# A change to a kernel

A Trainium2 kernel in raw Bass. Each change is traced through the code before it is run; then its result is given, and at the end why.

## The inputs

The reference program's inputs, by name, type and shape:

~~~text
L0_attn_x: float32 [1, 4096, 256]
L0_attn_Wqkv_w: float32 [256, 768]
L0_attn_Wqkv_b: float32 [768]
L0_attn_out_w: float32 [256, 256]
L0_attn_out_b: float32 [256]
L0_attn_W_static: float32 [16, 16, 16]
L0_attn_Lambda_raw: float32 [16, 16, 16]
L0_attn_Gamma: float32 [16, 16, 16]
L0_attn_gate_w1: float32 [256, 128]
L0_attn_gate_b1: float32 [128]
L0_attn_gate_w2: float32 [128, 16]
L0_attn_gate_b2: float32 [16]
L0_ffn_weight: float32 [256, 256]
L0_ffn_bias: float32 [256]
~~~

## The kernel

This version passes the check below. Parts that the changes do not touch are left out, as marked.

~~~python
import struct
from contextlib import ExitStack
import concourse.bass as bass
from concourse import mybir
F32 = mybir.dt.float32
BF16 = mybir.dt.bfloat16
F16 = mybir.dt.float16
I32 = mybir.dt.int32
ALU = mybir.AluOpType
ACT = mybir.ActivationFunctionType
AX = mybir.AxisListType
P = 128
T, D, H = 4096, 256, 16
HD = D // H
CH = 512
NCH = T // CH
TPC = CH // P
# ... lines 18 to 41 left out
EPS = 1e-5
# ... lines 43 to 73 left out
STATES = 4
# ... lines 75 to 79 left out
GATES_AT, PREFETCH_AT, PREFETCHED = 126, 130, 2
# ... lines 81 to 130 left out
def recurrence_steps(last):
    period = LAST_PERIOD if last else PERIOD
    moves, slots = {}, {}
    def add(at, t, *step):
        at.setdefault(max(t, 0), []).append(step)
    for B in range(N_BATCHES):
        t = period * B + SLOT_AT
        if B % 2 == 1:
            add(slots, t, "burst", 0, B // 2)
        for k in range(BATCH):
            if not (last and B + 2 >= N_BATCHES):
                at, when = (slots, t) if B % 2 == 1 else (moves, t + 1 + k)
                add(at, when, "scale", 0, BATCH * (B + 2) + k)
            if not (last and B + 3 >= N_BATCHES):
                add(moves, t + V_AFTER + k, "v_load", 0, BATCH * (B + 3) + k)
        if not (last and B + 1 >= N_BATCHES):
            add(slots, t, "scan", 0, B + 1)
    if last:
        add(moves, GATES_AT, "gate_sums", 0, 0)
        add(moves, GATES_AT + 1, "gate_exp", 0, 0)
        add(moves, GATES_AT + 2, "gate_inverse", 0, 0)
        for n in range(PREFETCHED):
            add(moves, PREFETCH_AT, "prefetch", 0, n)
    for b in range(1, N_SWEEPS + (0 if last else 1)):
        add(moves, period * (SWEEP_BATCHES * b - 5) + SLOT_AT + KQ_AFTER, "kq_load", 0, b)
        add(slots, period * (SWEEP_BATCHES * b - 3) + SLOT_AT + LAG_AFTER, "lag", 0, b)
# ... lines 157 to 264 left out
    found, before = {}, dict(tail)
# ... lines 266 to 303 left out
def preln_attention_ffn_kernel(nc, x, wqkv, bqkv, out_w, out_b, w_static, lam, gamma, gate_w1,
                               gate_b1, gate_w2, gate_b2, ffn_wt, ffn_b, out):
    ctx = ExitStack()
    with ctx:
        def sb(name, shape, dt=F32, where=ctx):
            return where.enter_context(nc.sbuf_tensor(name, shape, dt))
        def sem(name):
            return ctx.enter_context(nc.semaphore(name))
# ... lines 312 to 329 left out
        outw_sb = sb("outw_sb", [P, HALF, D])
        outb_sb = sb("outb_sb", [P, D])
        ffnb_sb = sb("ffnb_sb", [P, HALF])
        wq = sb("wq", [P, HALF, D], BF16)
        w_step = sb("w_step", [P, 1])
        neg_half = sb("neg_half", [P, TPC])
        weights_loaded, first_weights = sem("weights_loaded"), sem("first_weights")
        beats = sem("beats")
        credits = {}
        def free_sem(name, credit):
            s = sem(name)
            credits[name] = (s, credit)
            return s
        x_loaded = [sem(f"x_loaded{k}") for k in range(2)]
        stored = [free_sem(f"stored{k}", STORES_PER_CHUNK) for k in range(2)]
        stats_done, mv_done, rstd_done = sem("stats_done"), sem("mv_done"), sem("rstd_done")
        var_done, var2 = sem("var_done"), sem("var2")
        xn_ready = free_sem("xn_ready", 2)
        xnt_ready = free_sem("xnt_ready", 4)
        xnt_evac, xnt_high = free_sem("xnt_evac", 2), sem("xnt_high")
        squared, peak_found, peaks_summed, unit_ready = sem("squared"), sem("peak_found"), sem("peaks_summed"), sem("unit_ready")
        w_high, w_split = sem("w_high"), sem("w_split")
        proj_ready = free_sem("proj_ready", 2 * UNITS_PER_CHUNK)
        proj_evac = free_sem("proj_evac", UNITS_PER_CHUNK)
        high_done, low_done = sem("high_done"), sem("low_done")
        sides_made, bounds_ready, scales_ready = sem("sides_made"), sem("bounds_ready"), sem("scales_ready")
        shift_rows_ready = sem("shift_rows_ready")
        begun = sem("begun")
        vrow_ready, vrow_evac = sem("vrow_ready"), free_sem("vrow_evac", 2)
        z_ready, z_evac = free_sem("z_ready", 2), free_sem("z_evac", 1)
        dve_setup, act_setup, pool_setup = sem("dve_setup"), sem("act_setup"), sem("pool_setup")
        gate_chain, gate_exp = sem("gate_chain"), sem("gate_exp")
        vaug_ready = sem("vaug_ready")
        k_early_loaded = sem("k_early_loaded")
        loaded = {name: sem(f"{name}_loaded") for name in LOADS}
        max_ready, max_done = sem("max_ready"), free_sem("max_done", M_BANKS // SIDES)
        folded, shift_turned, shift_high = sem("folded"), sem("shift_turned"), sem("shift_high")
        shift_loaded = [free_sem(f"shift_loaded{k}", SHIFTED) for k in range(2)]
        scores_ready, exp_done = sem("scores_ready"), free_sem("exp_done", GH * TILES)
        values_done = free_sem("values_done", P_SLOTS)
        out_evacuated, out_turned = free_sem("out_evacuated", 1), free_sem("out_turned", 2)
        denom_ready, ones_ready = sem("denom_ready"), sem("ones_ready")
        y_stored = [free_sem(f"y_stored{k}", 16) for k in range(2)]
        turn_emptied, burst_emptied = free_sem("turn_emptied", TURN_CREDIT), free_sem("burst_emptied", N_BURSTS)
        kq_loaded = [sem(f"kq_loaded{k}") for k in range(2)]
        vexp_loaded = [sem(f"vexp_loaded{k}") for k in range(RING)]
        vch_loaded = sem("vch_loaded")
        u_made, u_scaled, pair_made, quad_scaled = sem("u_made"), sem("u_scaled"), sem("pair_made"), sem("quad_scaled")
        sums_made, scanned = free_sem("sums_made", 2), sem("scanned")
        carried, weighed = free_sem("carried", HALF * HD // BATCH), free_sem("weighed", 2 * BATCH)
        lag_products, lag_ready = sem("lag_products"), free_sem("lag_ready", 1)
        lag_emptied = free_sem("lag_emptied", STEP_LAGS)
        lag_weighted = free_sem("lag_weighted", 1)
        middle_scaled, middle_made = sem("middle_scaled"), free_sem("middle_made", 1)
        weights_peak = sem("weights_peak")
        gains_ready, weights_made = sem("gains_ready"), sem("weights_made")
        burst_done = free_sem("burst_done", 2)
        stp_stored = [free_sem(f"stp_stored{k}", 16) for k in range(2)]
        soft_loaded = [sem(f"soft_loaded{k}") for k in range(2)]
        x_again = [sem(f"x_again{k}") for k in range(2)]
        stp_turned, diff_made, diff_weighted = free_sem("stp_turned", 2), free_sem("diff_made", 2), sem("diff_weighted")
# ... lines 391 to 396 stand in the diff
        scaled, exponent_done, magic_done = sem("scaled"), sem("exponent_done"), sem("magic_done")
        shifted, rounded, r_turned = sem("shifted"), free_sem("rounded", 2), free_sem("r_turned", 2)
        rt_evac, ffn_ready = free_sem("rt_evac", 2), free_sem("ffn_ready", 2)
        ffn_biased, ffn_turned, out_made = free_sem("ffn_biased", 2), free_sem("ffn_turned", 2), free_sem("out_made", 2)
        out_stored = [free_sem(f"out_stored{k}", 16) for k in range(2)]
        early = ctx.enter_context(ExitStack())
        Q_st = sb("Q_st", [P, NCH, PAIRS, CH], F16, where=early)
        K_first = sb("K_first", [P, PAIRS, FIRST * CH], F16, where=early)
        decay_x = sb("decay_x", [P, HALF * SWEEP_BATCHES, BATCH * (BLOCKS + 1)], where=early)
        sum_e = sb("sum_e", [P, HALF, HD, PLACES, VW], where=early)
        lag_sum = sb("lag_sum", [P, HALF, P], where=early)
        pmax = sb("pmax", [P, 2, GH * TPC, NCH], where=early)
        neg_max = sb("neg_max", [P, 2, GH * TPC], where=early)
        soft = sum_e[:, :, :, :, :].rearrange("p f c e v -> p (f c e v)").rearrange("p (k j n) -> p k j n", k=2, j=TPC)
        spare = decay_x[:, :, :].rearrange("p s x -> p (s x)")
        stp = spare[:, 0:2 * HALF * CH].rearrange("p (k f t) -> p k f t", k=2, f=HALF)
        xres = spare[:, 2 * HALF * CH:2 * HALF * CH + 2 * TPC * D].rearrange("p (k j n) -> p k j n", k=2, j=TPC)
        alpha = z
        x_rows = x.rearrange("(n b p e) d -> p n b (e d)", p=P, b=2, e=PLACES)
        soft_rows = y_soft.rearrange("(n b p e) v -> p n b (e v)", p=P, b=2, e=PLACES)
        def load_mixed(sp, n):
            sp.dma_start(soft[:, n % 2], soft_rows[:, ORDER[n]:ORDER[n] + 1]).then_inc(soft_loaded[n % 2], 16)
            sp.dma_start(stp[:, n % 2], y_stp_t[:, :, PAD + ORDER[n] * CH:PAD + (ORDER[n] + 1) * CH]
                         .rearrange("f p t -> p f t")).then_inc(soft_loaded[n % 2], 16)
        def load_residual(sp, n):
            sp.dma_start(xres[:, n % 2], x_rows[:, ORDER[n]:ORDER[n] + 1]).then_inc(x_again[n % 2], 16)
        pro = ExitStack()
        with pro:
            mask_qk = sb("mask_qk", [P, P], BF16, where=pro)
            mask_kq = sb("mask_kq", [P, P], BF16, where=pro)
            wqkv_sb = sb("wqkv_sb", [P, HALF, 3 * D], where=pro)
            bqkv_sb = sb("bqkv_sb", [P, 6], where=pro)
            w1_sb = sb("w1_sb", [P, HALF, GATE], where=pro)
            b1_sb = sb("b1_sb", [P, 1], where=pro)
            w2_sb = sb("w2_sb", [P, H], where=pro)
            lam_sb = sb("lam_sb", [P, HALF * HD], where=pro)
            gamma_sb = sb("gamma_sb", [P, HALF * HD], where=pro)
            wst_sb = sb("wst_sb", [P, HALF * HD], where=pro)
            ffnw_sb = sb("ffnw_sb", [P, HALF * D], where=pro)
            wtmp = sb("wtmp", [P, 3, HALF * D], where=pro)
            wsmall = sb("wsmall", [P, 8], where=pro)
            w_square = sb("w_square", [P, HALF, 2 * D], where=pro)
            ones = sb("ones", [P, 2], where=pro)
            bounds = sb("bounds", [P, 4], where=pro)
            quarter = sb("quarter", [P, HALF], where=pro)
            ratio = sb("ratio", [P, HALF], where=pro)
            chan_scale = sb("chan_scale", [P, 4], where=pro)
            chan_bias = sb("chan_bias", [P, 4], where=pro)
            xin = sb("xin", [P, 2, TPC, D], where=pro)
            xn = sb("xn", [P, 2, TPC, D], where=pro)
            stats = sb("stats", [P, TPC, 6], where=pro)
            mv = sb("mv", [P, TPC, 2], where=pro)
            rstd = sb("rstd", [P, TPC], where=pro)
            var_eps = sb("var_eps", [P, TPC], where=pro)
            xn_t = sb("xn_t", [P, 2, 2, HALF, CH], F16, where=pro)
            w_parts = sb("w_parts", [P, 2, HALF, 3 * D], F16, where=pro)
            w1_parts = sb("w1_parts", [P, 2, HALF, GATE], F16, where=pro)
            w_peak = sb("w_peak", [P, 2], where=pro)
            every = sb("every", [P, P], where=pro)
            ffn_peaks = sb("ffn_peaks", [P, P], where=pro)
            w_unit = sb("w_unit", [P, 4], where=pro)
# ... lines 458 to 463 left out
            with nc.Block() as block:
# ... lines 465 to 536 left out
                def _(pool):
                    def power(c1):
                        pool.wait_ge(var_done, c1)
                        pool.tensor_tensor(rstd[:, :], var_eps[:, :], neg_half[:, :], ALU.pow).then_inc(rstd_done, 1)
# ... lines 541 to 551 left out
                    power(1)
# ... lines 553 to 571 left out
                    power(2)
# ... lines 573 to 583 left out
                    for c1 in range(3, NCH + 1):
                        low_half(c1 - 3)
                        power(c1)
# ... lines 587 to 695 left out
                def _(act):
# ... lines 697 to 710 left out
                    def columns(it, par):
# ... lines 712 to 749 left out
                    columns(0, 0)
# ... lines 751 to 756 left out
                    for it in range(NCH // 2 - 1):
                        for par in range(2):
                            products(it, par)
                            columns(it + par, 1 - par)
                            rows_and_logits(it, par)
                    products(NCH // 2 - 1, 0)
                    columns(NCH // 2 - 1, 1)
# ... lines 764 to 771 left out
                def _(dve):
                    def moments(it, par):
# ... lines 774 to 785 left out
                        dve.tensor_scalar(var_eps[:, :], mv[:, :, 1], EPS, None, ALU.add).then_inc(var_done, 1)
                    def normalise(it, par):
# ... lines 788 to 816 left out
                    normalise(0, 0)
# ... lines 818 to 832 left out
                    dve.scalar_tensor_tensor(out=bounds[:, :],
                                             in0=PS[:, 7, 0:8].rearrange("p (u e) -> p u e", e=2)[:, :, 0],
                                             scalar=float(D), in1=bounds[:, :], op0=ALU.mult, op1=ALU.add)\
# ... lines 836 to 860 left out
                    normalise(0, 1)
# ... lines 862 to 873 left out
                    def set_decays():
                        dve.wait_ge(act_setup, 1)
                        link(dve.tensor_scalar(lam_sb[:, :], lam_sb[:, :], 1.0, None, ALU.add))
                        link(dve.reciprocal(lam_sb[:, :], lam_sb[:, :]))
                        link(dve.tensor_scalar(decay[:, 0], lam_sb[:, :], -1.0, 1.0, ALU.mult, ALU.add))
# ... lines 879 to 897 left out
                    def set_ffn():
# ... lines 899 to 908 left out
                        link(dve.scalar_tensor_tensor(out=wtmp[:, 2], in0=wtmp[:, 0], scalar=-FP8_MAX, in1=wtmp[:, 1],
                                                      op0=ALU.max, op1=ALU.add))
# ... lines 911 to 921 left out
                    for it in range(NCH // 2 - 2):
                        for par in range(2):
# ... lines 924 to 930 left out
                            normalise(it + 1, par)
                            if it == 0 and par == 1:
                                set_ffn()
                    for c in range(NCH - 4, NCH):
                        early_pairs = EARLY_PAIRS.get(c, 0)
                        if NCH - 4 < c < NCH - 1:
# ... lines 937 to 939 left out
                            normalise((c + 1) // 2, (c + 1) % 2)
# ... lines 941 to 949 left out
        with att:
# ... lines 951 to 969 left out
            with nc.Block() as block:
                @block.sync
                def _(sp):
# ... lines 973 to 1012 left out
                    def walk(group, steps, turns, turns_before, last):
                        for step in steps:
# ... lines 1015 to 1050 left out
                            elif kind == "prefetch":
# ... lines 1052 to 1056 left out
                                load_residual(sp, s)
# ... lines 1058 to 1076 left out
                def _(pool):
                    def columns(B):
# ... lines 1079 to 1098 left out
                    def block_sums(g, B):
                        n1 = g * N_BATCHES + B + 1
                        own = sums[:, B % 2]
                        for k in range(0, BATCH, 2):
                            slot = BATCH * (B % 2) + k
                            pool.wait_ge(u_scaled, g * UNITS + BATCH * B + k + 2)
                            pool.tensor_tensor(pairs[:, B % 2, k:k + 2], pairs[:, B % 2, k:k + 2],
                                               v_exp[:, slot:slot + 2, 1:CH:2], ALU.add).then_inc(pair_made, 1)
                        pool.wait_ge(carried, n1)
                        pool.sem_inc(beats, 1)
                        pool.tensor_copy(own[:, :, 0], carry[:, columns(B)]).then_inc(sums_made, 1)
                        pool.wait_ge(pair_made, n1 * 2)
                        pool.sem_inc(beats, 1)
                        pool.tensor_tensor(own[:, :, 1:], pairs[:, B % 2, :, 0:PAIR:2],
                                           decay[:, 1, columns(B)].unsqueeze(2).broadcast_to([P, BATCH, BLOCKS]), ALU.mult)\
                            .then_inc(quad_scaled, 1)
                        pool.wait_ge(quad_scaled, n1)
                        pool.tensor_tensor(own[:, :, 1:], own[:, :, 1:], pairs[:, B % 2, :, 1:PAIR:2], ALU.add)\
                            .then_inc(sums_made, 1)
                    def weigh(g, B):
                        n1 = g * N_BATCHES + B + 1
                        own = odd[:, B % 2]
                        whole, middle = own[:, :, 0:2 * BLOCKS:2], own[:, :, 1:2 * BLOCKS:2]
                        pool.wait_ge(scanned, n1)
                        pool.sem_inc(beats, 1)
                        pool.tensor_copy(carry[:, columns(B)], own[:, :, 2 * BLOCKS]).then_inc(carried, 1)
                        pool.tensor_tensor(middle, whole,
                                           decay[:, 1, columns(B)].unsqueeze(2).broadcast_to([P, BATCH, BLOCKS]), ALU.mult)\
                            .then_inc(middle_scaled, 1)
                        pool.wait_ge(middle_scaled, n1)
                        pool.tensor_tensor(middle, middle, pairs[:, B % 2, :, 0:PAIR:2], ALU.add).then_inc(middle_made, 1)
# ... lines 1130 to 1132 left out
                        for k in range(BATCH):
                            pool.tensor_tensor(state[:, B % STATES, k].rearrange("p (c e) -> p c e", e=PLACES),
                                               own[:, k, 0:PAIR + 1].unsqueeze(2).broadcast_to([P, PAIR + 1, PLACES]), q,
                                               ALU.mult).then_inc(weighed, 1)
                    def group_batches(g, last):
                        for B in range(N_BATCHES):
                            b = B // SWEEP_BATCHES + 1
                            more_lags = not (last and b >= N_SWEEPS)
                            weigh(g, B)
# ... lines 1142 to 1163 left out
                def _(pe):
# ... lines 1165 to 1241 left out
                    def burst(g, n, bank):
# ... lines 1243 to 1257 left out
                        for k in range(BATCH):
                            for e, q in groups:
                                own = state[:, (2 * n + q) % STATES, k]
                                mm = pe.matmul(rows(e, q), sum_e[:, half, first + q * BATCH + k, e, :],
                                               own[:, 1 + e:1 + e + PLACES * (PAIR - 1) + 1:PLACES],
# ... lines 1263 to 1300 left out
                def _(act):
                    def walk(group, steps):
                        for step in steps:
# ... lines 1304 to 1311 left out
                            elif kind == "scale":
                                col = (s // SWEEP % HALF) * HD + s % SWEEP
                                B = s // BATCH
# ... lines 1315 to 1340 left out
                def _(dve):
                    def walk(group, steps):
                        for step in steps:
# ... lines 1344 to 1346 left out
                                pair, side, j, blk, width = max_item(s, n)
                                item = MAX_AT[s] + n
                                if n % SIDES == 0:
                                    continue
                                bank = S_BANKS + item // SIDES * SIDES % M_BANKS
                                dve.wait_ge(max_ready, g * N_MAX + item + 1)
                                dve.tensor_reduce(pmax[:, s % 2, pair * TPC + j:GH * TPC:PAIRS * TPC, blk],
                                                  PS[:, bank:bank + SIDES, 0:width], AX.X, ALU.max).then_inc(max_done, 1)
                            elif kind == "fold":
                                dve.wait_ge(max_done, g * (N_MAX // SIDES) + (MAX_AT[s] + MAXES[s] + M_BANKS) // SIDES)
                                dve.tensor_reduce(neg_max[:, s % 2, :], pmax[:, s % 2, :, 0:ORDER[s] + 1], AX.X, ALU.max,
                                                  negate=True).then_inc(folded, 1)
                            elif kind == "shift_split":
                                dve.wait_ge(shift_turned, g * NCH + s + 1)
                                dve.wait_ge(shift_loaded[s % 2], g * (SHIFTED * NCH // 2) + SHIFTED * (s // 2 + 1))
                                turned = PS[0:GH * TPC, step[3], 0:P]
                                dve.tensor_scalar(shift[:, s % 2, 0, :], turned, 1.0 / SHIFT_UNIT, None, ALU.mult)\
                                    .then_inc(shift_high, 1)
                                dve.wait_ge(shift_high, g * NCH + s + 1)
                                dve.scalar_tensor_tensor(out=shift[:, s % 2, 1, :], in0=turned, scalar=1.0 / SHIFT_UNIT,
                                                         in1=shift[:, s % 2, 0, :], op0=ALU.mult, op1=ALU.subtract)\
                                    .then_inc(turn_emptied, 1)
                            elif kind == "out_norm":
                                dve.wait_ge(out_turned, g * NCH + s + 3)
                                dve.wait_ge(y_stored[s % 2], g * (16 * NCH // 2) + 16 * (s // 2) + 16)
                                totals = PS[:, step[3], :].rearrange("p (j h v) -> p j h v", j=TPC, h=GH)
                                dve.reciprocal(rden[:, s % 2], totals[:, :, :, HD]).then_inc(denom_ready, 1)
                                dve.wait_ge(denom_ready, g * NCH + s + 1)
                                dve.tensor_tensor(y_sb[:, s % 2].rearrange("p j (h v) -> p j h v", h=GH),
                                                  totals[:, :, :, 0:HD],
                                                  rden[:, s % 2].unsqueeze(3).broadcast_to([P, TPC, GH, HD]), ALU.mult)\
                                    .then_inc(turn_emptied, 1)
                            elif kind == "gate_sums":
                                dve.tensor_tensor(z[:, :, :], z[:, :, :], b2_sb[:, :].unsqueeze(1).broadcast_to([P, NT, H]), ALU.add)\
                                    .then_inc(gate_chain, 1)
                            elif kind == "gate_inverse":
                                dve.wait_ge(gate_exp, 1)
                                dve.tensor_scalar(alpha[:, :, :], alpha[:, :, :], 1.0, None, ALU.add).then_inc(gate_chain, 1)
                                dve.wait_ge(gate_chain, 2)
                                dve.reciprocal(alpha[:, :, :], alpha[:, :, :]).then_inc(gate_chain, 1)
                            elif kind == "scan":
                                dve.wait_ge(sums_made, g * (2 * N_BATCHES) + 2 * s + 4)
                                dve.wait_ge(weighed, g * UNITS + BATCH * s + BATCH)
                                dve.wait_ge(carried, g * N_BATCHES + s - 1 + HALF * HD // BATCH)
                                dve.tensor_tensor_scan(odd[:, s % 2].rearrange("p u (x e) -> p (u x) e", e=2)[:, :, 0],
                                                       decay_x[:, s % (HALF * SWEEP_BATCHES), :],
                                                       sums[:, s % 2].rearrange("p u x -> p (u x)"), 0.0, ALU.mult, ALU.add)\
                                    .then_inc(scanned, 1)
                    dve.sem_inc(begun, 1)
                    dve.memset(PS[:, O_BANK, :], 0.0).then_inc(ones_ready, 1)
                    walk(0, FIRST_STEPS)
                    for group in range(NG):
                        walk(group, STEPS[group])
        fin = ExitStack()
        with fin:
            x1 = sb("x1", [P, NT, D], where=fin)
            xn2 = sb("xn2", [P, NT, D], where=fin)
            xb = sb("xb", [P, 2, TPC, D], where=fin)
            diff = sb("diff", [P, 2, TPC, D], where=fin)
            y = sb("y", [P, 2, TPC, D], where=fin)
# ... lines 1407 to 1412 stand in the diff
            nmr = sb("nmr2", [P, 2 * TPC], where=fin)
            amax = sb("amax", [P, NCH], where=fin)
            small = sb("small", [P, 8], where=fin)
            trial = sb("trial", [P, TPC], where=fin)
            peaks = sb("peaks", [P, P], where=fin)
            scl = sb("scl", [P, 2, TPC * D], where=fin)
            magic = sb("magic", [P, 2, TPC * D], where=fin)
            moved = sb("moved", [P, 2, TPC * D], where=fin)
            r_bf = sb("r_bf", [P, 2, TPC, D], BF16, where=fin)
            r_t = sb("r_t", [P, 2, HALF, CH], BF16, where=fin)
            ffn_t = sb("ffn_t", [P, 2, HALF, CH], BF16, where=fin)
            o_f = sb("o_f", [P, 2, TPC, D], where=fin)
            out_rows = out.rearrange("(n b p e) d -> p n b (e d)", p=P, b=2, e=PLACES)
            def tiles(it, par):
                return bass.ds(it * (2 * TPC) + par * TPC, TPC)
            def unrolled(*stages):
                for k in range(NCH + max(lag for lag, _ in stages)):
                    for lag, stage in stages:
                        if 0 <= k - lag < NCH:
                            stage((k - lag) // 2, (k - lag) % 2)
            def pipeline(engine, *stages):
                depth = max(lag for lag, _ in stages)
                peeled = depth + depth % 2
                def step(it, par, whole):
                    for lag, stage in stages:
                        if whole or 0 <= it * 2 + par - lag < NCH:
                            stage(it + (par - lag) // 2, (par - lag) % 2)
                for k in range(peeled):
                    step(k // 2, k % 2, False)
                with engine.Fori(peeled // 2, NCH // 2) as it:
                    step(it, 0, True)
                    step(it, 1, True)
                for k in range(NCH, NCH + depth):
                    step(k // 2, k % 2, False)
            with nc.Block() as block:
                @block.sync
                def _(sp):
                    for n in range(PREFETCHED, NCH):
# ... lines 1451 to 1458 stand in the diff
                    for par in range(2):
                        sp.wait_ge(out_stored[par], 16 * (NCH // 2 + 1))
                @block.gpsimd
                def _(pool):
                    def weigh(it, par):
                        pool.wait_ge(gate_chain, 3)
                        pool.wait_ge(diff_made, it * 2 + par + 3)
                        pool.tensor_tensor(diff[:, par].rearrange("p j (h v) -> p j h v", h=H),
                                           diff[:, par].rearrange("p j (h v) -> p j h v", h=H),
                                           alpha[:, ORDER[it * 2 + par] * TPC:(ORDER[it * 2 + par] + 1) * TPC, :].unsqueeze(3).broadcast_to([P, TPC, H, HD]),
                                           ALU.mult).then_inc(diff_weighted, 1)
                    def power(it, par):
                        pool.wait_ge(var2, it * 2 + par + 1)
                        own = slice(par * TPC, (par + 1) * TPC)
                        pool.tensor_tensor(rstd[:, own], var_eps[:, own], neg_half[:, :], ALU.pow).then_inc(rstd2, 1)
                        pool.wait_ge(rstd2, it * 2 + par + 1)
                        pool.tensor_tensor(nmr[:, own], neg_mean[:, own], rstd[:, own], ALU.mult).then_inc(nmr2, 1)
                    def residual(it, par):
                        pool.wait_ge(x_again[par], it * 16 + 16)
                        pool.wait_ge(x1_made, it * 2 + par + 1)
# ... lines 1479 to 1485 stand in the diff
                        pool.wait_ge(shifted, n - 1)
                        pool.tensor_scalar(scl[:, n % 2], xn2[:, n * TPC:(n + 1) * TPC, :].rearrange("p j n -> p (j n)"),
                                           small[:, 4:5], FP8_MAX, ALU.mult, ALU.min).then_inc(scaled_ahead, 1)
                    pool.wait_ge(scale_chain, N_SCALE)
                    for n in range(2, NCH):
                        scale(n)
                @block.tensor
                def _(pe):
                    def turn_stp(it, par):
                        pe.wait_ge(soft_loaded[par], it * LOADS_PER_CHUNK + LOADS_PER_CHUNK)
                        pe.wait_ge(y_made, it * 2 + par + 1)
                        for half in range(HALF):
                            for j in range(TPC):
                                mm = pe.transpose(PS[:, 2 * par + half, j * P:(j + 1) * P],
                                                  stp[:, par, half, j % 2 * PAIR + j // 2 * P:j % 2 * PAIR + (j // 2 + 1) * P],
                                                  ident[:, :])
                        mm.then_inc(stp_turned, 1)
                    def turn_y(it, par):
                        pe.wait_ge(y_made, it * 2 + par + 3)
                        pe.wait_ge(yt_evac, it * 4 + par * 2 + 2)
                        for c in range(HALF):
                            for j in range(TPC):
                                mm = pe.transpose(PS[:, 4 + c, j * P:(j + 1) * P], y[:, par, j, c * P:(c + 1) * P],
                                                  ident[:, :])
                        mm.then_inc(y_turned, 1)
                    def project(it, par):
                        pe.wait_ge(yt_evac, it * 4 + par * 2 + 4)
                        pe.wait_ge(x1_made, it * 2 + par + 2)
                        for j in range(TPC):
                            for c in range(HALF):
                                mm = pe.matmul(PS[:, 6 + j // 2, (j % 2) * D:(j % 2 + 1) * D],
                                               y_t[:, par, c, j * P:(j + 1) * P], outw_sb[:, c, :],
                                               start=(c == 0), stop=(c == HALF - 1))
                        mm.then_inc(attn_ready, 1)
                    pipeline(pe, (0, turn_stp), (2, project), (1, turn_y))
                    pe.wait_ge(peak_ready, 2)
                    pe.matmul(PS[:, 4, 0:P], peaks[:, :], ident[:, :], start=True, stop=True).then_inc(amax_all, 1)
                    def turn_rounded(it, par):
                        pe.wait_ge(rounded, it * 2 + par + 3)
                        pe.wait_ge(rt_evac, it * 2 + par + 1)
                        turned = PS[:, par, :].bitcast(BF16)
                        for c in range(HALF):
                            for j in range(TPC):
                                mm = pe.transpose(turned[:, c * CH + j * P:c * CH + (j + 1) * P],
                                                  r_bf[:, par, j, c * P:(c + 1) * P], ident_bf[:, :])
                        mm.then_inc(r_turned, 1)
                    def ffn(it, par):
                        pe.wait_ge(rt_evac, it * 2 + par + 3)
                        pe.wait_ge(ffn_biased, it * 2 + par + 1)
                        for f in range(HALF):
                            for c in range(HALF):
                                mm = pe.matmul(PS[:, 2 + 2 * par + f, :], wq[:, c, f * P:(f + 1) * P], r_t[:, par, c, :],
                                               start=(c == 0), stop=(c == HALF - 1))
                        mm.then_inc(ffn_ready, 1)
                    def turn_ffn(it, par):
                        pe.wait_ge(ffn_biased, it * 2 + par + 3)
                        pe.wait_ge(out_made, it * 2 + par + 1)
                        turned = PS[:, 6 + par, :].bitcast(BF16)
                        for j in range(TPC):
                            for f in range(HALF):
                                mm = pe.transpose(turned[:, j * D + f * P:j * D + (f + 1) * P],
                                                  ffn_t[:, par, f, j * P:(j + 1) * P], ident_bf[:, :])
                        mm.then_inc(ffn_turned, 1)
                    pipeline(pe, (0, turn_rounded), (1, turn_ffn), (0, ffn))
                @block.scalar
                def _(act):
                    def columns(it, par):
                        act.wait_ge(y_turned, it * 2 + par + 1)
                        act.wait_ge(attn_ready, it * 2 + par + 1)
                        for c in range(HALF):
                            act.activation(y_t[:, par, c, :], PS[:, 4 + c, :], ACT.Identity).then_inc(yt_evac, 1)
                    def deviate(it, par):
                        act.wait_ge(mean2, it * 2 + par + 1)
                        for j in range(TPC):
                            n = par * TPC + j
                            row = bass.ds(it * (2 * TPC) + par * TPC + j, 1)
                            ins = act.activation(xn2[:, row, :], x1[:, row, :], ACT.Square,
                                                 bias=neg_mean[:, n:n + 1], accum_out=squares[:, n:n + 1])
                        ins.then_inc(squares_made, 1)
                    def normalise(it, par):
                        act.wait_ge(nmr2, it * 2 + par + 1)
                        for j in range(TPC):
                            row = bass.ds(it * (2 * TPC) + par * TPC + j, 1)
                            ins = act.activation(xn2[:, row, :], x1[:, row, :], ACT.Identity,
# ... lines 1570 to 1576 stand in the diff
                        act.activation(r_t[:, par].rearrange("p c t -> p (c t)"), PS[:, par, :].bitcast(BF16),
                                       ACT.Identity).then_inc(rt_evac, 1)
                    def dequantise(it, par):
                        act.wait_ge(ffn_ready, it * 2 + par + 3)
                        act.wait_ge(ffn_turned, it * 2 + par + 1)
                        for f in range(HALF):
                            ins = act.activation(ffn_t[:, par, f, :], PS[:, 2 + 2 * par + f, :], ACT.Identity,
                                                 bias=ffnb_sb[:, f:f + 1], scale=small[:, 6:7])
                        ins.then_inc(ffn_biased, 1)
                    act.wait_ge(scale_chain, N_SCALE)
# ... lines 1587 to 1592 stand in the diff
                        return PS[:, 2 * par + half, :].rearrange("p (j i h) -> p j h i", j=TPC, i=HD)
                    def difference(it, par):
                        dve.wait_ge(stp_turned, it * 2 + par + 3)
                        for f in range(HALF):
                            cols = slice(f * P, (f + 1) * P)
                            ins = dve.tensor_tensor(by_head(diff[:, par, :, cols]), recurrence(par, f),
                                                    by_head(soft[:, par, :, cols]), ALU.subtract)
                        ins.then_inc(diff_made, 1)
                    def merge(it, par):
                        dve.wait_ge(diff_weighted, it * 2 + par + 1)
                        for f in range(HALF):
                            cols = slice(f * P, (f + 1) * P)
                            ins = dve.tensor_tensor(by_head(y[:, par, :, cols]), recurrence(par, f),
                                                    by_head(diff[:, par, :, cols]), ALU.subtract)
                        ins.then_inc(y_made, 1)
                    def add_attention(it, par):
                        dve.wait_ge(attn_ready, it * 2 + par + 3)
                        dve.wait_ge(xb_made, it * 2 + par + 3)
                        for j in range(TPC):
                            row = bass.ds(it * (2 * TPC) + par * TPC + j, 1)
                            ins = dve.scalar_tensor_tensor(out=x1[:, row, :].rearrange("p a n -> p (a n)"),
                                                           in0=PS[:, 6 + j // 2, (j % 2) * D:(j % 2 + 1) * D], scalar=1.0,
                                                           in1=xb[:, par, j, :], op0=ALU.mult, op1=ALU.add,
                                                           accum_out=sums_x[:, par * TPC + j:par * TPC + j + 1])
# ... lines 1617 to 1633 stand in the diff
                    dve.tensor_copy(peaks[:, :], small[:, 0:1].broadcast_to([P, P])).then_inc(peak_ready, 1)
                    n_scale = 0
                    def link(ins):
                        nonlocal n_scale
                        n_scale += 1
                        ins.then_inc(scale_chain, 1)
                        dve.wait_ge(scale_chain, n_scale)
                    dve.wait_ge(amax_all, 1)
                    link(dve.tensor_reduce(small[:, 1:2], PS[:, 4, 0:P], AX.X, ALU.max))
                    link(dve.tensor_scalar(small[:, 2:3], small[:, 1:2], 1e-12, None, ALU.max))
                    link(dve.reciprocal(small[:, 3:4], small[:, 2:3]))
                    link(dve.tensor_scalar(small[:, 4:5], small[:, 3:4], FP8_MAX, FP8_MAX, ALU.mult, ALU.min))
                    link(dve.reciprocal(small[:, 5:6], small[:, 4:5]))
                    link(dve.tensor_tensor(small[:, 6:7], small[:, 5:6], w_step[:, :], ALU.mult))
                    def quantise(it, par):
                        n1 = it * 2 + par + 1
                        if isinstance(it, int):
                            dve.tensor_scalar(scl[:, par], xn2[:, tiles(it, par), :].rearrange("p j n -> p (j n)"),
                                              small[:, 4:5], FP8_MAX, ALU.mult, ALU.min).then_inc(scaled, 1)
                            dve.wait_ge(scaled, n1)
                        else:
                            dve.wait_ge(scaled_ahead, n1 - 2)
                            dve.sem_inc(beats, 1)
                        dve.tensor_scalar(magic[:, par].bitcast(I32), scl[:, par].bitcast(I32), EXPONENT_BITS, None,
                                          ALU.bitwise_and).then_inc(exponent_done, 1)
                        dve.wait_ge(exponent_done, n1)
                        dve.tensor_scalar(magic[:, par], magic[:, par], FP8_MIN_NORMAL, ROUND_TO_3_BITS, ALU.max,
                                          ALU.mult).then_inc(magic_done, 1)
                        dve.wait_ge(magic_done, n1)
                        dve.scalar_tensor_tensor(out=moved[:, par], in0=scl[:, par], scalar=-FP8_MAX, in1=magic[:, par],
                                                 op0=ALU.max, op1=ALU.add).then_inc(shifted, 1)
                        dve.wait_ge(shifted, n1)
                        dve.wait_ge(r_turned, n1)
                        dve.tensor_tensor(r_bf[:, par].rearrange("p j n -> p (j n)"), moved[:, par], magic[:, par],
                                          ALU.subtract).then_inc(rounded, 1)
                    def add_ffn(it, par):
                        dve.wait_ge(ffn_turned, it * 2 + par + 3)
                        dve.wait_ge(out_stored[par], it * 16 + 16)
                        dve.tensor_tensor(o_f[:, par], x1[:, tiles(it, par), :],
                                          PS[:, 6 + par, :].bitcast(BF16).rearrange("p (j n) -> p j n", n=D), ALU.add)\
                            .then_inc(out_made, 1)
                    pipeline(dve, (0, quantise), (2, add_ffn))
def kernel(L0_attn_x, L0_attn_Wqkv_w, L0_attn_Wqkv_b, L0_attn_out_w, L0_attn_out_b, L0_attn_W_static,
           L0_attn_Lambda_raw, L0_attn_Gamma, L0_attn_gate_w1, L0_attn_gate_b1, L0_attn_gate_w2,
           L0_attn_gate_b2, L0_ffn_weight, L0_ffn_bias):
    import numpy as np
    import concourse.bacc as bacc
    from concourse.bass_utils import run_bass_kernel_spmd
    def by_row(a):
        return np.asarray(a).reshape(HALF, HPH, HD, HD).transpose(1, 3, 0, 2).reshape(P, HALF * HD)
    inputs = {
        "x": np.asarray(L0_attn_x).reshape(T, D),
        "wqkv": np.asarray(L0_attn_Wqkv_w),
        "bqkv": np.asarray(L0_attn_Wqkv_b).reshape(6, P).T,
        "out_w": np.asarray(L0_attn_out_w),
        "out_b": np.asarray(L0_attn_out_b).reshape(1, D),
        "w_static": by_row(L0_attn_W_static),
        "lam": by_row(L0_attn_Lambda_raw),
        "gamma": by_row(L0_attn_Gamma),
        "gate_w1": np.asarray(L0_attn_gate_w1),
        "gate_b1": np.asarray(L0_attn_gate_b1).reshape(GATE, 1),
# ... lines 1695 to 1706 left out
~~~

## The check

Each version is built for the chip and then run in the instruction-level simulator with its race detector on. The run must end, and the outputs must be finite and agree with the reference within bounds. A version can fail by a data race, a semaphore race, a deadlock, NaN or inf, wrong values, a read of memory that it has not written, or a refusal by the build. The simulator fills memory that was never written with NaN and refuses most reads of bytes that still belong to an earlier tile. The race detector takes semaphore waits and drains, with what follows from them, as order. Queue order serves between TensorE's matmuls and transposes, except in the row-tile case below; on another engine it does not order a compute instruction's write after an earlier compute instruction's read, whatever the distance. It also counts as data races, when nothing orders them, two engines on one PSUM bank and 32-partition quadrant, reads included; two matmuls from different row tiles of one tiling mode into one bank and quadrant; and two Pool instructions in which different Q7 cores both read or both write the same 16 partitions, the cores being counted from each operand's start partition. A wait on an engine's compute instruction covers its earlier compute instructions. Most reads of SBUF or PSUM bytes last written under another tensor's name are refused, padding included.

## Change 1, to the kernel above

~~~diff
--- before.py
+++ after.py
@@ -391,6 +391,7 @@
         xb_made, y_made, y_turned = free_sem("xb_made", 2), free_sem("y_made", 2), sem("y_turned")
         yt_evac, attn_ready, x1_made = free_sem("yt_evac", 2), free_sem("attn_ready", 2), free_sem("x1_made", 2)
         mean2, squares_made, rstd2, nmr2 = sem("mean2"), sem("squares_made"), sem("rstd2"), sem("nmr2")
+        rows_set = sem("rows_set")
         xn2_made, amax_made, amax_all = sem("xn2_made"), sem("amax_made"), sem("amax_all")
         scale_chain, peak_ready = sem("scale_chain"), sem("peak_ready")
         scaled_ahead, trial_made = sem("scaled_ahead"), sem("trial_made")
@@ -1407,6 +1408,8 @@
             y_t = sb("y_t", [P, 2, HALF, CH], where=fin)
             sums_x = sb("sums_x", [P, 2 * TPC], where=fin)
             squares = sb("squares", [P, 2 * TPC], where=fin)
+            ones_row = sb("ones_row", [P, TPC], where=fin)
+            eps_row = sb("eps_row", [P, TPC], where=fin)
             rstd = sb("rstd2", [P, 2 * TPC], where=fin)
             var_eps = sb("var_eps2", [P, 2 * TPC], where=fin)
             neg_mean = sb("neg_mean", [P, 2 * TPC], where=fin)
@@ -1451,8 +1454,11 @@
                         sp.wait_ge(diff_made, n + 1)
                         sp.wait_ge(stp_turned, n + 1)
                         load_mixed(sp, n)
-                        sp.wait_ge(xb_made, n + 1)
-                        load_residual(sp, n)
+                        if n > PREFETCHED:
+                            sp.wait_ge(xb_made, n)
+                            load_residual(sp, n - 1)
+                    sp.wait_ge(xb_made, NCH)
+                    load_residual(sp, NCH - 1)
                     for n in range(NCH):
                         sp.wait_ge(out_made, n + 3)
                         sp.dma_start(out_rows[:, ORDER[n]:ORDER[n] + 1], o_f[:, n % 2]).then_inc(out_stored[n % 2], 16)
@@ -1479,7 +1485,7 @@
                         pool.tensor_tensor(xb[:, par], xres[:, par],
                                            outb_sb[:, :].unsqueeze(1).broadcast_to([P, TPC, D]), ALU.add)\
                             .then_inc(xb_made, 1)
-                    unrolled((0, weigh), (1, residual), (3, power))
+                    unrolled((1, residual), (0, weigh), (3, power))
                     pool.tensor_scalar(trial[:, :], neg_half[:, :], neg_half[:, 0:1], FP8_MAX, ALU.mult, ALU.min)\
                         .then_inc(trial_made, 1)
                     def scale(n):
@@ -1570,7 +1576,7 @@
                                                  bias=nmr[:, par * TPC + j:par * TPC + j + 1],
                                                  scale=rstd[:, par * TPC + j:par * TPC + j + 1])
                         ins.then_inc(xn2_made, 1)
-                    unrolled((1, columns), (3, normalise), (2, deviate))
+                    unrolled((1, columns), (2, deviate), (3, normalise))
                     def rounded_columns(it, par):
                         act.wait_ge(r_turned, it * 2 + par + 3)
                         act.wait_ge(ffn_ready, it * 2 + par + 1)
@@ -1587,6 +1593,9 @@
                     pipeline(act, (0, rounded_columns), (0, dequantise))
                 @block.vector
                 def _(dve):
+                    dve.memset(ones_row[:, :], 1.0).then_inc(rows_set, 1)
+                    dve.memset(eps_row[:, :], EPS).then_inc(rows_set, 1)
+                    dve.wait_ge(rows_set, 2)
                     def by_head(rows):
                         return rows.rearrange("p j (h i) -> p j h i", h=HPH)
                     def recurrence(par, half):
@@ -1617,17 +1626,19 @@
                         ins.then_inc(x1_made, 1)
                         dve.wait_ge(x1_made, it * 2 + par + 3)
                         own = slice(par * TPC, (par + 1) * TPC)
-                        dve.tensor_scalar(neg_mean[:, own], sums_x[:, own], -1.0 / D, None, ALU.mult).then_inc(mean2, 1)
+                        dve.scalar_tensor_tensor(out=neg_mean[:, own], in0=sums_x[:, own], scalar=-1.0 / D, in1=ones_row[:, :],
+                                                 op0=ALU.mult, op1=ALU.mult).then_inc(mean2, 1)
                     def variance(it, par):
                         dve.wait_ge(squares_made, it * 2 + par + 1)
                         own = slice(par * TPC, (par + 1) * TPC)
-                        dve.tensor_scalar(var_eps[:, own], squares[:, own], 1.0 / D, EPS, ALU.mult, ALU.add).then_inc(var2, 1)
+                        dve.scalar_tensor_tensor(out=var_eps[:, own], in0=squares[:, own], scalar=1.0 / D, in1=eps_row[:, :],
+                                                 op0=ALU.mult, op1=ALU.add).then_inc(var2, 1)
                     def largest(it, par):
                         dve.wait_ge(xn2_made, it * 2 + par + 1)
                         dve.tensor_reduce(amax[:, bass.ds(it * 2 + par, 1)],
                                           xn2[:, tiles(it, par), :].rearrange("p j n -> p (j n)"), AX.X, ALU.max,
                                           apply_absolute_value=True).then_inc(amax_made, 1)
-                    unrolled((0, difference), (1, merge), (4, largest), (3, variance), (2, add_attention))
+                    unrolled((1, merge), (0, difference), (5, largest), (3, variance), (2, add_attention))
                     dve.wait_ge(amax_made, NCH)
                     dve.tensor_reduce(small[:, 0:1], amax[:, :], AX.X, ALU.max).then_inc(peak_ready, 1)
                     dve.wait_ge(peak_ready, 1)
~~~

### Trace

1. The hunks in order.
 - New semaphore `rows_set`.
 - New fp32 tensors `ones_row` and `eps_row`, [P, TPC].
 - SP issues `load_residual(n - 1)` after `load_mixed(n)`, with the last residual load after the loop.
 - Pool step k becomes residual(k-1), weigh(k), power(k-3).
 - ACT step k becomes columns(k-1), deviate(k-2), normalise(k-3); normalise used to precede deviate.
 - DVE sets the two rows and waits `rows_set` 2.
 - `neg_mean` and `var_eps` come from `scalar_tensor_tensor` with those rows.
 - DVE step k becomes merge(k-1), difference(k), largest(k-5), variance(k-3), add_attention(k-2). It was difference, merge, largest(k-4), variance, add_attention.

2. Are the new rows written before they are read? Two memsets increment `rows_set`, and `dve.wait_ge(rows_set, 2)` stands ahead of `unrolled`. All operands are SBUF [P, 4] fp32 starting at partition 0, so neither the quadrants nor PSUM come into question. The values are sums·(-1/D)·1 and squares/D+EPS, as before. The new rows hold 32 bytes per partition. The wait closes this.

3. SP residual loads. The loop runs n = 2..7. n=2 loads only the mixed pair; n=3 waits `xb_made` 3 and loads residual 2; n=7 loads residual 6; the tail waits 8 and loads residual 7. Each residual m still waits `xb_made` m+1. With credit 2 that is m-1 real counts, so residual(m-2) has emptied slot m%2. Chunks 0 and 1 are prefetched. Every chunk is loaded once, under the same condition as before.

4. Can the delayed load close a cycle? residual(m) needs load_residual(m), which follows load_mixed(m+1). That waits `diff_made` m+2 (difference(m-1)) and `stp_turned` m+2 (turn_stp(m-1)). difference(m-1) sits in DVE step m-1 behind merge(m-2), which needs weigh(m-2) in Pool step m-2. residual(m) is in Pool step m+1. For m=2: load_mixed(3) needs difference(1); DVE step 1 needs weigh(0) from Pool step 0. The chain points backwards.

5. Pool's residual before weigh. residual(m) waits `x1_made` m+1, real m-1, so add_attention(m-2) in DVE step m. That step needs merge(m-1), hence weigh(m-1) in Pool step m-1, plus largest(m-5), hence power(m-5) in Pool step m-2. All lie before Pool step m+1. power(k-3) needs variance(k-3) in DVE step k, whose merge(k-1) needs weigh(k-1). On ACT, deviate(k-2) needs add_attention(k-2), which needs project(k-2) and columns(k-2), one ACT step earlier. No deadlock appears.

6. merge ahead of difference: is `y[:, par]` free? merge(k-1) overwrites what turn_y(k-3) reads. Its step no longer waits turn_stp(k) first, but difference(k-1) in step k-1 waited `stp_turned` for turn_stp(k-1), which PE issues after turn_y(k-3). For k=3: difference(2) waits turn_stp(2) in PE step 2; turn_y(0) is in PE step 1. Covered. For `diff`, difference(k) waits turn_stp(k), which waits `y_made` k+1, that is merge(k-2). That also covers weigh(k-2), because merge waits `diff_weighted`.

7. `rstd`/`nmr` slots. power(m+2) rewrites what normalise(m) reads. It waits `var2` m+3, hence deviate(m+2), in ACT step m+4; normalise(m) is in ACT step m+3, ahead of it. This one holds despite the swap.

8. `squares` and `var_eps`. deviate(m+2) waits add_attention(m+2) in DVE step m+4, behind variance(m) in step m+3. variance(m+2) in DVE step m+5 follows largest(m), whose `xn2_made` wait brings power(m). Both are ordered.

9. `neg_mean`: add_attention(m+2) writes slot par again. Who still reads the old values? deviate(m), as bias, and power(m) on Pool: `pool.tensor_tensor(nmr[:, own], neg_mean[:, own], rstd[:, own], ALU.mult).then_inc(nmr2, 1)`. deviate(m) is covered by variance(m)'s wait on `squares_made`. For power(m), take m=0, with add_attention(2) in DVE step 4.
 - In the old order, DVE step 4 ran largest(0), which waits `xn2_made` 1, so normalise(0), so `nmr2` 1, so power(0). Also variance(1) waited deviate(1), which stood behind normalise(0) on ACT.
 - Now DVE step 4 is merge(3), difference(4), variance(1), add_attention(2); k-5 is -1, so there is no largest. largest(0) is in step 5, after the write.

10. Does another wait cover power(0), which is last in Pool step 3?
 - variance(1) waits deviate(1), ACT step 3: columns(2), deviate(1), normalise(0). deviate(1) now precedes normalise(0), so nothing follows about power(0).
 - merge(3) waits `diff_weighted` 4, weigh(3), Pool step 3: residual(2), weigh(3), power(0). weigh(3) precedes power(0).
 - add_attention(2) waits `xb_made` 5, residual(2), first in Pool step 3.
 - It also waits `attn_ready` 5, project(2), which rests on columns(2) and `x1_made` 4, add_attention(1). In front of it turn_stp(4) rests on merge(2) and load_mixed(4).
 - load_mixed(4) rests on difference(2) and turn_stp(2); SP before it waited `xb_made` 3, residual(0).
 - The `x1_made` wait inside add_attention(2) is on DVE's own work.
 None reaches power(0).

11. So the DVE write of `neg_mean[:, 0:4]` in add_attention(2) and Pool's read of it in power(0) are unordered. The Trainium skill states that engines are independent and meet only through semaphores. The same gap repeats for m=1..5, ending with add_attention(7) against power(5). All deciding stage bodies are printed.

12. The rest: `amax` has its own column per chunk; `dve.wait_ge(amax_made, NCH)` still collects all eight, and `unrolled` runs 13 trips for lag 5. The `xn2` rows of deviate(m) and normalise(m) remain ordered through `nmr2`. Banks 0 to 3 stay guarded by `y_made`.

13. Weighing: loads, new rows and lags hold without a cycle. Moving largest to lag 5 together with putting deviate before normalise removes both paths that ordered power(m) before the rewrite of `neg_mean`. The detector goes by order, not timing, so a data race on `neg_mean` is the expected first failure.

Verdict before the run: it fails with a data race (chance of passing: 5 in 100).

### Result

The version failed with a data race.

~~~text
RaceCondition: Single-core race (core 0)
WRITE(neg_mean) without proper synchronization with prior op READ(neg_mean) which is Pool instruction #1130, but this WRITE is only synchronized with Pool instructions through #1128.
Prior Instruction I-30476 :  PL TensorTensor wait:S[rstd2]>=1 out=[dt.float32@nmr2_set:[[8, 128], [1, 4]]] in=[dt.float32@neg_mean_set:[[8, 128], [1, 4]], dt.float32@rstd2_set:[[8, 128], [1, 4]]] op=AluOpType.mult  update:S[nmr2]++1
Current Instruction I-31043 : DVE TensorScalarPtr wait:S[x1_made]>=5 out=[dt.float32@neg_mean_set:[[8, 128], [1, 4]]] in=[dt.float32@sums_x_set:[[8, 128], [1, 4]], -0.00390625, dt.float32@ones_row_set:[[4, 128], [1, 4]]] op0=AluOpType.mult reverse0=False op1=AluOpType.mult reverse1=False apply_transpose=False is_tensor_scalar_addr=False is_scalar_tensor_tensor=True is_tensor_tensor_scan=False negate_second_output=False  update:S[mean2]++1
~~~

## Trying a fix

Steps 9 to 11 found it: Pool #1130 is power(0)'s `nmr` product, gated by `rstd2` 1, and the DVE write waiting `x1_made` 5 is add_attention(2)'s `neg_mean`. Order reaches only #1128. The repair must supply power(m) before add_attention(m+2)'s write; a direct `nmr2` wait keeps both new lags.

~~~diff
--- before.py
+++ after.py
@@ -1627,4 +1627,6 @@
                         dve.wait_ge(x1_made, it * 2 + par + 3)
                         own = slice(par * TPC, (par + 1) * TPC)
+                        if it > 0:
+                            dve.wait_ge(nmr2, it * 2 + par - 1)
                         dve.scalar_tensor_tensor(out=neg_mean[:, own], in0=sums_x[:, own], scalar=-1.0 / D, in1=ones_row[:, :],
                                                  op0=ALU.mult, op1=ALU.mult).then_inc(mean2, 1)
~~~

Chunk 2 waits `nmr2` 1, chunk 7 waits 6, so each rewrite follows its slot's Pool read. power(m) sits in Pool step m+3 and needs variance(m) in DVE step m+3, before the new wait in step m+4, so no cycle forms. A later `nmr2` increment may come early, but follows the counted ones on Pool. The main risk is another race hidden behind the first; steps 6 to 8 hold on rereading. Chance of passing: 88 in 100.

The patched version passed the check.

The pass confirms that the `nmr2` wait closes the race and that the count brings no deadlock; the patched version was not run on a chip. The wait cures the fault: it holds chunk m's `neg_mean` write, and what follows it on DVE, behind power(m-2). No printed line asks for a second mend. "keeps both new lags" is wrong: only largest has a new lag, 5 for 4; on ACT the order alone changed.

## Why change 1 failed

The rule that decides the case is that engines are ordered only through semaphores, as the Trainium skill ("Trainium Architecture — The Big Picture") has it, so a slot's rewrite must wait, directly or through other waits, for its reader on the other engine.

Before the change, largest at lag 4 and normalise ahead of deviate each brought that wait to DVE. A chip could be harmed too: if Pool were late, chunk 0 would get chunk 2's mean (not run).

The trace in hindsight. The forecast was right, by the real cause. Steps 9 and 10 decided it: step 9 names both lost paths, and step 10 shows that DVE reaches Pool only as far as weigh(3), which agrees with where the message's order ends.

The patched version, which adds only the `nmr2` wait, settles for the checker the doubts over delayed residual loads, merge ahead of difference, and the new rows.

To carry over. When a stage's lag grows or two stages swap on one engine, list the waits each stage brought to those behind it. For every buffer whose slots are reused, check that the rewrite is still ordered, directly or through a chain of other waits, after each read of the old slot, including a read whose order came only through another engine's queue.
